# A change to a kernel

A Trainium2 kernel in raw Bass. Each change is traced through the code before it is run; then its result is given, and at the end why.

## The inputs

From the reference program:

~~~python
kernel_name = 'mk_seq_postln_d1_jaxref_r8_e2594e'
_drawn_inputs = setup_inputs
def setup_inputs(seed: int=0):
    np.random.seed(seed)
    _w = jnp.asarray
    def _L0_attn_setup():
        import jax, jax.numpy as jnp
        import numpy as np
        D = 128
        H = 16
        DH = D // H
        B, N = (4, 128)
        key = jax.random.key(seed)
        k0, k1, k2 = jax.random.split(key, 3)
        x = jax.random.normal(k0, (B, N, D), jnp.float32)
        Wkqv = jax.random.normal(k1, (H, D, 2 * D + DH), jnp.float32) * 0.02
        bkqv = jnp.zeros((H, 2 * D + DH), jnp.float32)
        Wp = jax.random.normal(k2, (D, D), jnp.float32) * 0.02
        bp = jnp.zeros((D,), jnp.float32)
        return {'x': x, 'Wkqv': Wkqv, 'bkqv': bkqv, 'Wp': Wp, 'bp': bp}
    _L0_attn_in = _L0_attn_setup()
    def _L0_ffn_setup():
        import jax, jax.numpy as jnp
        import numpy as np
        B, S, D, E, H, K = (4, 256, 128, 8, 512, 2)
        EPS = 1e-06
        def _ln(x, scale, bias):
            m = jnp.mean(x, axis=-1, keepdims=True)
            v = jnp.mean(jnp.square(x - m), axis=-1, keepdims=True)
            return (x - m) * jax.lax.rsqrt(v + EPS) * scale + bias
        key = jax.random.key(seed)
        ks = jax.random.split(key, 4)
        s1 = 1.0 / np.sqrt(D)
        s2 = 1.0 / np.sqrt(H)
        return {'x': jax.random.normal(ks[0], (B, S, D), jnp.float32), 'router_ln_scale': jnp.ones((D,), jnp.float32), 'router_ln_bias': jnp.zeros((D,), jnp.float32), 'router_w': jax.random.normal(ks[1], (E, D), jnp.float32) * s1, 'router_b': jnp.zeros((E,), jnp.float32), 'expert_ln_scale': jnp.ones((E, D), jnp.float32), 'expert_ln_bias': jnp.zeros((E, D), jnp.float32), 'w1': jax.random.normal(ks[2], (E, H, D), jnp.float32) * s1, 'b1': jnp.zeros((E, H), jnp.float32), 'w2': jax.random.normal(ks[3], (E, D, H), jnp.float32) * s2, 'b2': jnp.zeros((E, D), jnp.float32)}
    _L0_ffn_in = _L0_ffn_setup()
    _d = {'L0_attn_x': _L0_attn_in['x'], 'L0_attn_Wkqv': _L0_attn_in['Wkqv'], 'L0_attn_bkqv': _L0_attn_in['bkqv'], 'L0_attn_Wp': _L0_attn_in['Wp'], 'L0_attn_bp': _L0_attn_in['bp'], 'L0_ffn_router_ln_scale': _L0_ffn_in['router_ln_scale'], 'L0_ffn_router_ln_bias': _L0_ffn_in['router_ln_bias'], 'L0_ffn_router_w': _L0_ffn_in['router_w'], 'L0_ffn_router_b': _L0_ffn_in['router_b'], 'L0_ffn_expert_ln_scale': _L0_ffn_in['expert_ln_scale'], 'L0_ffn_expert_ln_bias': _L0_ffn_in['expert_ln_bias'], 'L0_ffn_w1': _L0_ffn_in['w1'], 'L0_ffn_b1': _L0_ffn_in['b1'], 'L0_ffn_w2': _L0_ffn_in['w2'], 'L0_ffn_b2': _L0_ffn_in['b2']}
    _x0 = _d['L0_attn_x']
    _d['L0_attn_x'] = jax.random.normal(jax.random.fold_in(jax.random.key(seed), 1), (4, 512, 128), dtype=_x0.dtype)
    del _x0
    return _d
def setup_inputs(seed=0):
    import zlib
    import numpy as np
    out = dict(_drawn_inputs(seed))
    spreads = {'L0_attn_bkqv': (0.0, 0.1),
     'L0_attn_bp': (0.0, 0.1),
     'L0_ffn_router_ln_scale': (1.0, 0.2),
     'L0_ffn_router_ln_bias': (0.0, 0.1),
     'L0_ffn_router_b': (0.0, 0.1),
     'L0_ffn_expert_ln_scale': (1.0, 0.2),
     'L0_ffn_expert_ln_bias': (0.0, 0.1),
     'L0_ffn_b1': (0.0, 0.1),
     'L0_ffn_b2': (0.0, 0.1)}
    factors = {'L0_attn_Wkqv': 2.936}
    for name, (base, spread) in spreads.items():
        noise = np.random.default_rng([zlib.crc32(name.encode()), seed]).standard_normal(out[name].shape)
        drawn = base * np.exp(spread * noise) if base else spread * noise
        out[name] = jnp.asarray(drawn.astype(out[name].dtype))
    for name, factor in factors.items():
        out[name] = (out[name] * factor).astype(out[name].dtype)
    return out
~~~

## The kernel

This version passes the check below. Parts that the changes do not touch are left out, as marked.

~~~python
from contextlib import ExitStack
import numpy as np
import concourse.bass as bass
from concourse import mybir
B, N, D = 4, 512, 128
H, DH = 16, 8
E, HID = 8, 512
P = 128
JT = N // P
NT = B * JT
T = B * N
HC = HID // P
G = H * B
# ... lines 14 to 18 left out
VC = H * DH + H
EPS_LN, EPS_MOE = 1e-5, 1e-6
MASKED = -1e30
# ... lines 22 to 33 stand in the diff
    def at(self, lag):
        return Step(self.rounds, self.r - lag)
# ... lines 36 to 48 left out
    def half(self):
        return self.rounds + self.r // (2 * B)
    @property
    def parity(self):
        return (self.r // B) % 2
FIRST_STEP, LOOP_STEP, LAST_STEP = -2, 6, G + 3
def attention_steps(eng, emit, after=lambda k: None):
# ... lines 56 to 58 left out
    rounds = G // 8 - 1
# ... lines 60 to 62 left out
    for r in range(LOOP_STEP, LAST_STEP - 8 * rounds + 1):
        emit(Step(rounds, r))
        after(8 * rounds + r)
def wait(eng, sem, value):
# ... lines 67 to 73 stand in the diff
    gates_dram = nc.dram_tensor("gates_by_expert", [E, T], f32, kind="Internal").ap()
    ctx = ExitStack()
    early = ExitStack()
    with ctx:
        def sb(name, shape, dt, stack=ctx):
            return stack.enter_context(nc.sbuf_tensor(name, shape, dt))
        def sem(name):
            return ctx.enter_context(nc.semaphore(name))
        ident = sb("ident", [P, P], f32)
        ident16 = sb("ident16", [P, P], bf16)
        future = sb("future", [P, P], bf16)
        ones = sb("ones", [P, P], f32)
# ... lines 86 to 90 left out
        xs = sb("xs", [P, NT, D], f32)
# ... lines 92 to 106 stand in the diff
        w1_lb_sum = sb("w1_lb_sum", [P, HC], f32)
        b1_s = [sb(f"b1_s{p}", [P, HC], f32) for p in range(2)]
        saT = sb("saT", [P, 2, N], f32)
        x_pre = sb("x_pre", [P, B, JT, D], f32)
# ... lines 111 to 126 left out
        m_all = sb("m_all", [P, H, 2, D], f32r, early)
        v_all = sb("v_all", [P, H, NT, VS], bf16, early)
        s_all = sb("s_all", [P, H, 1 + NT], f32, early)
# ... lines 130 to 137 left out
        o_inv = sb("o_inv", [P, 4, JT], f32, early)
# ... lines 139 to 149 stand in the diff
        p32 = sb("p32", [P, NP, SC], f32, early)
        p_hi = sb("p_hi", [P, NP, SC], f16, early)
        p_lo = sb("p_lo", [P, NP, SC], f16, early)
        t_s = [sb("t_hi", [P, 4, N], f32r, early), sb("t_lo", [P, 4, N], f32r, early)]
# ... lines 154 to 163 left out
        ps_rows = ctx.enter_context(nc.psum_tensor("ps_rows", [P, 3, 512], f32))
        ps_sT = ctx.enter_context(nc.psum_tensor("ps_sT", [P, 3, 512], f32))
        ps_t, ps_o = bank
# ... lines 167 to 176 stand in the diff
        s_sdve = sem("setup_bank_read_by_vector")
# ... lines 178 to 182 left out
        s_xbp = sem("x_plus_bp_ready")
        s_vcw = sem("vc_weights_ready")
        s_v32 = sem("v32_ready")
        s_rw = sem("router_weights_ready")
# ... lines 187 to 192 left out
        s_sT, s_exp, s_mask = sem("scoresT_ready"), sem("exp_ready"), sem("mask_ready")
# ... lines 194 to 207 stand in the diff
        s_mv = [sem(f"moments{b}_ready") for b in range(B)]
        s_rstd_z = [sem(f"rstd_of_both_norms{b}_ready") for b in range(B)]
# ... lines 210 to 212 left out
        s_pairs = sem("logits_compared")
# ... lines 214 to 225 stand in the diff
        s_h, s_g, s_hhi, s_hlo = sem("hidden_in_bank"), sem("gelu_ready"), sem("h_hi_ready"), sem("h_lo_ready")
        s_used, s_yg, s_acc = sem("hidden_units_used"), sem("y_gated"), sem("acc_ready")
        s_fT, s_fmv, s_frstd = sem("moe_out_in_bank"), sem("final_moments"), sem("final_rstd")
# ... lines 229 to 240 stand in the diff
        AFTER_POOL = {66: ["R0"], 67: ["R1", "R2"]}
# ... lines 242 to 254 left out
        class Unit:
            def __init__(self, rounds, r):
                self.rounds, self.r = rounds, r
            def ahead(self, n):
                return Unit(self.rounds, self.r + n)
# ... lines 260 to 266 left out
            def expert(self):
                return self.rounds * 2 + self.r // UNITS
            @property
            def parity(self):
                return (self.r // UNITS) % 2
            @property
            def half(self):
                return self.rounds + self.r // (2 * UNITS)
            @property
            def tile(self):
                return (self.r // HC) % B
            @property
            def chunk(self):
                return self.r % HC
# ... lines 281 to 287 stand in the diff
            for r in range(2 * UNITS):
                emit(Unit(0, r))
            rounds = E // 2 - 1
            with eng.Fori(1, rounds) as i:
# ... lines 292 to 299 left out
        def has_next(unit, n=1):
            return not isinstance(unit.rounds, int) or unit.expert + n < E
        def is_first(unit):
            return isinstance(unit.rounds, int) and unit.expert == 0
        def bank_of(name):
            if name[0] == "C":
                return banks[4 + int(name[1])]
            return mid_bank[mid_order.index(name) % 2]
        def tiles_of(bk):
# ... lines 309 to 330 stand in the diff
                h = rounds * 2 + hh
                p = hh % 2
                first = isinstance(rounds, int)
                if first:
                    sp.wait_ge(s_sact, act_done(J_B))
                    sp.wait_ge(s_sdve, dve_done(J_B - 1))
                else:
                    sp.wait_ge(s_t, h * 4 - 4)
# ... lines 339 to 345 left out
            def head_values(rounds, hh):
# ... lines 347 to 352 left out
                sp.dma_start(v_cur[p][:], v_all[:, h, :, :]).then_inc(s_v[p], 16)
# ... lines 354 to 357 left out
            with sp.Fori(1, H // 2) as i:
                for hh in range(2):
                    head(i, hh)
# ... lines 361 to 368 stand in the diff
                t0 = b * N
                sp.wait_ge(s_gTs, b + 1)
                sp.dma_start(gates_dram[:, t0:t0 + N], gatesT[:, t0:t0 + N]).then_inc(s_gdram[b], 16)
                sp.wait_ge(s_gdram[b], 16)
                for e, s_gb_e in enumerate((s_gb0, s_gb1)):
                    sp.dma_start(gate_b[e][:, t0:t0 + N], gates_dram[e, t0:t0 + N].unsqueeze(0).to_broadcast([P, N])).then_inc(s_gb_e[b], 16)
            def next_loads(unit):
                if unit.r % UNITS == 0 and has_next(unit) and not is_first(unit):
                    e = unit.expert + 1
# ... lines 378 to 385 stand in the diff
                sp.wait_ge(s_fin, b + 1)
                sp.dma_start(out[b].rearrange("(j p) d -> p j d", p=P), x_out[:, b % 2, :, :]).then_inc(s_out[b], 16)
            for b in range(B):
                sp.wait_ge(s_out[b], 16)
        @block.gpsimd
        def _(pool):
            done = [0]
            def link(ins):
                done[0] += 1
                ins.then_inc(s_pchain, 1)
                pool.wait_ge(s_pchain, done[0])
# ... lines 397 to 409 left out
            pool.affine_select(out=order[:], in_=order[:], compare_op=ALU.is_ge, fill=0.0, base=-1,
                               pattern=[[1, E], [-1, E]], channel_multiplier=0).then_inc(s_const, 1)
            ident_b = ident[:].unsqueeze(1).to_broadcast([P, JT, P])
            v4 = v32[:].rearrange("p t (h e) -> p h t e", h=H)
            def subtract_v1():
                pool.wait_ge(s_v1, 1)
                for h0 in range(0, H, 4):
                    hs = slice(h0, h0 + 4)
# ... lines 418 to 426 stand in the diff
                if s.real:
                    pool.wait_ge(s_exp, s.g + 1)
                    pool.sem_inc(s_seen, 1)
                    for at in (0, 7 * P):
# ... lines 431 to 450 left out
            def heads_output(k):
                s = k.at(4)
                if s.real:
# ... lines 454 to 459 left out
                    dst = sa_all[:, s.b * JT:(s.b + 1) * JT, :].rearrange("p j (h e) -> p j h e", h=H)[:, :, s.head, :]
# ... lines 461 to 476 left out
            def choose_experts(b):
                pool.wait_ge(s_pairs, b + 1)
                wait(pool, s_gate, b - 1)
                lg, half = logits[:, b % 2], half_kept[:, b % 2]
# ... lines 481 to 498 left out
            def gate_first_expert(b):
# ... lines 500 to 502 left out
                pool.tensor_tensor(tokens, tokens, gate_b[0][:, b * N:(b + 1) * N], ALU.mult).then_inc(s_acc, 1)
# ... lines 504 to 506 left out
            def full_step(k):
# ... lines 508 to 519 stand in the diff
            attention_steps(pool, full_step, after)
            def unit_step(unit):
# ... lines 522 to 524 left out
                if unit.r % UNITS == 2 and has_next(unit):
                    nxt = unit.ahead(UNITS)
                    bias_product(nxt.expert, nxt.half, nxt.parity)
                if unit.chunk == HC - 1 and not is_first(unit):
# ... lines 529 to 531 left out
                    wait(pool, s_acc, n)
                    pool.tensor_tensor(acc[:, tokens], acc[:, tokens], y_g[:, unit.tile % 2, :], ALU.add).then_inc(s_acc, 1)
            expert_units(pool, unit_step)
            for name in END_POOL:
                do(name)
# ... lines 537 to 563 stand in the diff
            def step(k):
                s = k.at(1)
                if s.real:
                    act.wait_ge(s_sT, s.g + 1)
                    wait(act, s_lo, s.g - NP + 1)
# ... lines 569 to 576 left out
                if s.real:
                    if s.b == 0:
                        act.wait_ge(s_s[s.parity], 16 * s.half + 16)
                    act.wait_ge(s_t, s.g + 1)
                    wait(act, s_sT, s.g - 3)
                    act.activation(t_s[0][:, s.r % 4, :], ps_t[:], ACT.Identity, bias=s_cur[s.parity][:, 0:1]).then_inc(s_thi, 1)
                s = k.at(1)
                if s.real:
# ... lines 585 to 593 stand in the diff
                act.activation(saT[:, b % 2, :], bank_of(f"A{b}"), ACT.Copy).then_inc(s_saT, 1)
            def z_hi(b):
                act.wait_ge(s_zT, b + 1)
                act.activation(xt[0][:, b * N:(b + 1) * N], bank_of(f"G{b}"), ACT.Copy).then_inc(s_zhi, 1)
# ... lines 598 to 600 left out
            def copy_gatesT(b):
                act.wait_ge(s_gT, b + 1)
                act.activation(gatesT[:, b * N:(b + 1) * N], bank_of(f"M{b}")[0:E, :], ACT.Copy).then_inc(s_gTs, 1)
            mid = {"A": copy_saT, "G": z_hi, "L": tanh_of_margins, "M": copy_gatesT}
# ... lines 605 to 612 stand in the diff
                if k == 0:
# ... lines 614 to 618 left out
            def unit_step(unit):
                work_between(unit, UNIT_ACT, {}, do)
                v = unit.ahead(W2_LAG)
                if v.real:
                    act.wait_ge(s_h, v.u + 1)
                    if v.r % UNITS == 0:
                        act.wait_ge(s_b1, v.expert + 1)
                    wait(act, s_used, v.u - NH + 1)
                    act.activation(h32[:, v.r % NH, :], hid_bank_of(v), ACT.Gelu,
                                   bias=b1_s[v.parity][:, v.chunk:v.chunk + 1]).then_inc(s_g, 1)
                    act.wait_ge(s_g, v.u + 1)
# ... lines 630 to 636 stand in the diff
            done = [0]
            def link(ins):
                done[0] += 1
                ins.then_inc(s_vchain, 1)
                dve.wait_ge(s_vchain, done[0])
# ... lines 642 to 688 stand in the diff
                    dve.wait_ge(s_rowsc, s.g + 1)
                    wait(dve, s_diag, s.g - 3)
                    for j in range(JT):
                        bk, at = R_AT[j]
# ... lines 693 to 761 left out
            mid = {"C": residual, "Z": experts_norm, "G": z_lo, "J": compare_logits, "L": gates_of_kept,
# ... lines 763 to 780 stand in the diff
                dve.wait_ge(s_lbs, e + 1)
                b1c = cols[:, C_B1:C_B1 + E * HC].rearrange("p (e c) -> p e c", e=E)[:, e, :]
                dve.tensor_tensor(b1_s[p][:], w1_lb_sum[:], b1c, ALU.add).then_inc(s_b1, 1)
# ... lines 784 to 798 stand in the diff
            def unit_step(unit):
                work_between(unit, UNIT_DVE, LAST_DVE, do)
                v = unit.ahead(W2_LAG)
                if v.real:
                    dve.wait_ge(s_hhi, v.u + 1)
                    dve.tensor_tensor(h_lo[:, v.r % NH, :], h32[:, v.r % NH, :], h_hi[:, v.r % NH, :].bitcast(f32),
                                      ALU.subtract).then_inc(s_hlo, 1)
                if unit.r < 0:
                    return
                if has_next(unit):
# ... lines 809 to 815 stand in the diff
                    dve.wait_ge(s_used, (n + 1) * HC)
                    if is_first(unit):
                        dve.tensor_scalar(acc[:, tokens], y_bank[unit.tile % 2], cols[:, C_B2:C_B2 + 1], None, ALU.add).then_inc(s_yg, 1)
# ... lines 819 to 832 left out
        def _(pe):
            def three(dst, lhs, rhs, start=True, stop=True):
                pe.matmul(dst, lhs[0], rhs[0], start=start, stop=False)
                pe.matmul(dst, lhs[0], rhs[1], start=False, stop=False)
                return pe.matmul(dst, lhs[1], rhs[0], start=False, stop=stop)
            pe.wait_ge(s_const, 1)
            for n in range(JOBS):
                if n >= 8:
# ... lines 841 to 899 stand in the diff
                    pe.wait_ge(s_thi, s.g + 1)
                    wait(pe, s_max, s.g)
                    for j in range(JT):
                        bk, at = R_AT[j]
                        dst = ps_rows[:, bk, at:at + (j + 1) * P]
# ... lines 905 to 908 left out
                if s.real:
# ... lines 910 to 913 left out
                    for j in range(JT):
                        for m in range(j + 1):
                            at = T_AT[m] + (j - m) * P
# ... lines 917 to 977 left out
            def mid(name):
# ... lines 979 to 989 left out
                else:
# ... lines 991 to 1007 stand in the diff
                        pe.wait_ge(s_w1s, v.expert + 1)
                    if is_first(v) and v.chunk == 0:
                        pe.wait_ge(s_zlo, v.tile + 1)
                    wait(pe, s_g, v.u - PH + 1)
                    c, t0 = v.chunk, v.tile * N
                    three(hid_bank_of(v), [w[:, c * P:(c + 1) * P] for w in w1_s[v.parity]], [w[:, t0:t0 + N] for w in xt]).then_inc(s_h, 1)
                if unit.r < 0:
                    return
                if unit.r % UNITS == 0:
                    pe.wait_ge(s_w2s, unit.expert + 1)
                pe.wait_ge(s_hlo, unit.u + 1)
                n = unit.expert * B + unit.tile
                if unit.chunk == 0:
                    wait(pe, s_yg, n - 1)
# ... lines 1022 to 1036 stand in the diff
    from concourse import mybir as _mybir
# ... lines 1038 to 1045 stand in the diff
    post_ln_layer(nc, *args)
    r = _run(nc, [arrays], core_ids=[0])
    return r.results[0]["out"]
~~~

## The check

Each version is built for the chip and then run in the instruction-level simulator with its race detector on. The run must end, and the outputs must be finite and agree with the reference within bounds. A version can fail by a data race, a semaphore race, a deadlock, NaN or inf, wrong values, a read of memory that it has not written, or a refusal by the build. The simulator fills memory that was never written with NaN and refuses most reads of bytes that still belong to an earlier tile. The race detector takes semaphore waits and drains, with what follows from them, as order. Queue order serves between TensorE's matmuls and transposes, except in the row-tile case below; on another engine it does not order a compute instruction's write after an earlier compute instruction's read, whatever the distance. It also counts as data races, when nothing orders them, two engines on one PSUM bank and 32-partition quadrant, reads included; two matmuls from different row tiles of one tiling mode into one bank and quadrant; and two Pool instructions in which different Q7 cores both read or both write the same 16 partitions, the cores being counted from each operand's start partition. A wait on an engine's compute instruction covers its earlier compute instructions. Most reads of SBUF or PSUM bytes last written under another tensor's name are refused, padding included.

## Change 1, to the kernel above

~~~diff
--- before.py
+++ after.py
@@ -22,12 +22,14 @@
 P_SCALE = float(np.log(64.0))
 T_AT = {0: 0, 1: 4 * P, 3: 7 * P, 2: 8 * P}
 R_AT = {3: (0, 0), 2: (1, 0), 0: (1, 3 * P), 1: (2, 0)}
-C_BK, C_BQ, C_LS, C_LB, C_B2 = 0, H, 2 * H, 2 * H + E, 2 * H + 2 * E
+C_BK, C_BQ, C_LS, C_B2 = 0, H, 2 * H, 2 * H + E
 C_B1 = C_B2 + E
-C_RLS = C_B1 + E * HC
-C_RLB = C_RLS + 1
-C_RW = C_RLB + 1
+C_RLB = C_B1 + E * HC
+C_RLS = C_RLB + 1
+C_RW = C_RLS + 1
 C_ALL = C_RW + E
+R_BV, R_BP, R_RB = 0, H * DH, H * DH + D
+R_ALL = R_RB + E
 class Step:
     def __init__(self, rounds, r):
         self.rounds, self.r = rounds, r
@@ -67,7 +69,7 @@
     if isinstance(value, int) and value <= 0:
         return
     eng.wait_ge(sem, value)
-def post_ln_layer(nc, x, wkqv, bkqv, wp, bp, rls, rlb, rw, rb, els, elb, w1, b1, w2, b2, out):
+def post_ln_layer(nc, x, xT_in, wkT_in, wqT_in, wv_in, wp_in, columns, rows, elb, w1, w1T_in, w2T_in, out):
     f32, f32r = mybir.dt.float32, mybir.dt.float32r
     bf16, f16 = mybir.dt.bfloat16, mybir.dt.float16
     ACT, ALU, AX = mybir.ActivationFunctionType, mybir.AluOpType, mybir.AxisListType
@@ -92,15 +94,16 @@
         xt = [sb("xt_hi", [P, T], f32r), sb("xt_lo", [P, T], f32r)]
         cols = sb("cols", [P, C_ALL], f32)
         rw_s = sb("rw_s", [P, E], f32)
-        rwf = sb("rwf", [P, E], f32)
         rbias = sb("rbias", [P, E], f32)
         rlb_b = sb("rlb_b", [P, P], f32)
-        vc_bias = sb("vc_bias", [P, VC + D], f32)
+        row_bias = sb("row_bias", [P, R_ALL], f32)
+        c_bias = sb("c_bias", [P, H], f32)
         wp_s = sb("wp_s", [D, D], f32)
         lb_b = sb("lb_b", [P, E, D], f32)
         sa_all = sb("sa_all", [P, NT, D], f32)
-        w1_raw = [sb(f"w1_raw{p}", [P, HC, D], f32) for p in range(2)]
-        w2_raw = [sb(f"w2_raw{p}", [D, HID], f32) for p in range(2)]
+        w1_rows = [sb(f"w1_rows{p}", [P, HC, D], f32) for p in range(2)]
+        w1_raw = [sb(f"w1_raw{p}", [D, HID], f32) for p in range(2)]
+        w2_raw = [sb(f"w2_raw{p}", [P, HC, D], f32) for p in range(2)]
         w1_s = [[sb(f"w1_{n}{p}", [D, HID], f32r) for n in ("hi", "lo")] for p in range(2)]
         w2_s = [[sb(f"w2_{n}{p}", [P, HC, D], f32r) for n in ("hi", "lo")] for p in range(2)]
         w1_lb = sb("w1_lb", [P, HC, D], f32)
@@ -139,11 +142,9 @@
         o_sum = sb("o_sum", [P, 2, JT, DH], f32, early)
         setup = ExitStack()
         v32 = sb("v32", [P, NT, H * DH], f32, setup)
-        w_raw = sb("w_raw", [D, H, 2 * D + DH], f32, setup)
         wkT = sb("wkT", [D, H, D + 1], f32, setup)
         wqT = sb("wqT", [D, H, D], f32, setup)
-        rows = sb("rows", [C_ALL, P], f32, setup)
-        row1 = sb("row1", [1, H * DH + D + E], f32, setup)
+        x_T = sb("x_T", [P, T], f32, setup)
         bias_prod = sb("bias_prod", [P, H], f32, setup)
         vc32 = sb("vc32", [P, VC], f32, setup)
         setup.close()
@@ -167,10 +168,14 @@
         banks = [ps_t[:, :], ps_o[:, :]] + [ps_rows[:, i, :] for i in range(3)] + [ps_sT[:, i, :] for i in range(3)]
         sT = ps_sT[:].rearrange("p a n -> p (a n)")[:, 0:SC]
         s_const = sem("const_ready")
-        s_rows_in = sem("small_rows_loaded")
-        s_x_in = [sem(f"x{b}_loaded") for b in range(B)]
+        s_cols_in = sem("columns_loaded")
+        s_rows_in = sem("rows_loaded")
+        s_x_in = sem("x_loaded")
+        s_xT_in = [sem(f"xT{b}_loaded") for b in range(B)]
+        s_xhi, s_xlo = sem("xT_hi_ready"), sem("xT_lo_ready")
         s_w_in = [sem(f"w{i}_loaded") for i in range(4)]
-        s_misc_in = sem("row_biases_loaded")
+        s_wv_in = sem("wv_loaded")
+        s_lb_in = sem("expert_biases_loaded")
         s_wp_in = sem("wp_loaded")
         s_fill = sem("setup_bank_filled")
         s_sact = sem("setup_bank_read_by_scalar")
@@ -194,14 +199,13 @@
         s_seen = sem("exp_seen_by_pool")
         s_hi, s_lo, s_pv, s_o = sem("p_hi_ready"), sem("p_lo_ready"), sem("pv_ready"), sem("o_saved")
         block = ctx.enter_context(nc.Block())
-        J_X, J_W, J_R, J_M, J_B, J_V = 0, 4, 12, 13, 21, 22
+        J_B, J_V = H // 2, H // 2 + 1
         JOBS = J_V + NT // 2
-        act_reads = [n < J_V and not (J_W <= n < J_R and (n - J_W) % 2) for n in range(JOBS)]
-        dve_reads = [not (J_W <= n < J_R and (n - J_W) % 2 == 0) for n in range(JOBS)]
+        X_SPLIT = (5, 6, 7, 8)
         def act_done(n):
-            return sum(act_reads[:n + 1])
+            return min(n + 1, J_V)
         def dve_done(n):
-            return sum(dve_reads[:n + 1])
+            return n + 1
         s_inv, s_osum, s_sa = sem("o_inverse_ready"), sem("o_sum_steps"), sem("sa_ready")
         s_saT_ps, s_saT = sem("saT_in_bank"), sem("saT_ready")
         s_att, s_xpre = sem("attention_out_in_bank"), sem("x_pre_ready")
@@ -214,12 +218,12 @@
         s_margin, s_tanh = sem("margins_ready"), sem("tanh_ready")
         s_gate, s_gT, s_gTs = sem("gates_ready"), sem("gatesT_in_bank"), sem("gatesT_ready")
         s_gdram = [sem(f"gates{b}_in_dram") for b in range(B)]
+        s_w1r_in = [sem(f"w1_rows_loaded{p}") for p in range(2)]
         s_w1_in = [sem(f"w1_loaded{p}") for p in range(2)]
         s_w2_in = [sem(f"w2_loaded{p}") for p in range(2)]
         s_gb0 = [sem(f"first_gates_broadcast{b}") for b in range(B)]
         s_gb1 = [sem(f"second_gates_broadcast{b}") for b in range(B)]
         s_gb = [sem(f"gates_broadcast{p}") for p in range(2)]
-        s_wT = sem("expert_weightsT_in_banks")
         s_w1s, s_w2hi, s_w2s = sem("w1_split"), sem("w2_hi_ready"), sem("w2_split")
         s_w1h = sem("w1_hi_ready")
         s_lb, s_lbs, s_b1 = sem("w1_lb_ready"), sem("w1_lb_summed"), sem("b1_ready")
@@ -229,12 +233,10 @@
         s_fin = sem("final_ready")
         s_out = [sem(f"out{b}_stored") for b in range(B)]
         UNITS = B * HC
-        PH = 2
-        hid_bank = banks[0:2]
+        PH = 4
+        hid_bank = banks[0:2] + banks[4:6]
         mid_bank = banks[2:4]
-        w_bank = banks[4:6]
         y_bank = banks[6:8]
-        setup_w_bank = banks[6:8]
         AFTER_PE = {64: ["A0"], 65: ["C0", "A1"], 66: ["C1", "A2", "C2"], 67: ["A3", "C3"]}
         AFTER_ACT = {64: ["A0"], 65: ["A1"], 66: ["A2"], 67: ["A3"]}
         AFTER_DVE = {66: ["C0"], 67: ["C1", "Z0", "C2"]}
@@ -281,7 +283,7 @@
         def hid_bank_of(unit):
             return hid_bank[unit.r % PH]
         W2_LAG = 3
-        PREP_PE, PREP_W1HI, PREP_W1LO, PREP_W2HI, PREP_W2LO, PREP_B1 = 3, 4, 5, 5, 6, 7
+        PREP_W1HI, PREP_W1LO, PREP_W2HI, PREP_W2LO, PREP_B1 = 4, 5, 5, 6, 8
         def expert_units(eng, emit):
             for r in range(-W2_LAG, 0):
                 emit(Unit(0, r))
@@ -309,22 +311,22 @@
             return bk.rearrange("p (j n) -> p j n", j=JT)
         @block.sync
         def _(sp):
-            for b in range(B):
-                sp.dma_start(xs[:, b * JT:(b + 1) * JT, :], x[b].rearrange("(j p) d -> p j d", p=P)).then_inc(s_x_in[b], 16)
-            for dst, src in ((rows[C_BK:C_BK + H], bkqv[:, 0:D]), (rows[C_BQ:C_BQ + H], bkqv[:, D:2 * D]),
-                             (rows[C_LS:C_LS + E], els), (rows[C_LB:C_LB + E], elb), (rows[C_B2:C_B2 + E], b2),
-                             (rows[C_B1:C_B1 + E * HC], b1.rearrange("e (c h) -> (e c) h", c=HC)),
-                             (rows[C_RLS:C_RLS + 1], rls.unsqueeze(0)), (rows[C_RLB:C_RLB + 1], rlb.unsqueeze(0)),
-                             (rows[C_RW:C_RW + E], rw)):
-                sp.dma_start(dst, src).then_inc(s_rows_in, 16)
-            sp.dma_start(row1[:, 0:H * DH].rearrange("p (h e) -> p h e", h=H), bkqv[:, 2 * D:].unsqueeze(0)).then_inc(s_misc_in, 16)
-            sp.dma_start(row1[:, H * DH:H * DH + D], bp.unsqueeze(0)).then_inc(s_misc_in, 16)
-            sp.dma_start(row1[:, H * DH + D:], rb.unsqueeze(0)).then_inc(s_misc_in, 16)
-            sp.dma_start(wp_s[:], wp).then_inc(s_wp_in, 16)
-            sp.dma_start(lb_b[:], elb.unsqueeze(0).to_broadcast([P, E, D])).then_inc(s_misc_in, 16)
+            sp.dma_start(cols[:], columns).then_inc(s_cols_in, 16)
+            for i in range(4):
+                sp.dma_start(wkT[:, 4 * i:4 * i + 4, :], wkT_in[:, 4 * i:4 * i + 4, :]).then_inc(s_w_in[i], 16)
+            sp.dma_start(vc32[:, 0:H * DH], wv_in).then_inc(s_wv_in, 16)
+            sp.dma_start(row_bias[:], rows.unsqueeze(0).to_broadcast([P, R_ALL])).then_inc(s_rows_in, 16)
+            sp.dma_start(xs[:], x.rearrange("b (j p) d -> p (b j) d", p=P)).then_inc(s_x_in, 16)
+            sp.dma_start(wp_s[:], wp_in).then_inc(s_wp_in, 16)
+            sp.dma_start(lb_b[:], elb.unsqueeze(0).to_broadcast([P, E, D])).then_inc(s_lb_in, 16)
             def load_weights(e, p):
-                sp.dma_start(w1_raw[p][:], w1[e].rearrange("(c h) d -> h c d", c=HC)).then_inc(s_w1_in[p], 16)
-                sp.dma_start(w2_raw[p][:], w2[e]).then_inc(s_w2_in[p], 16)
+                sp.dma_start(w1_raw[p][:], w1T_in[e]).then_inc(s_w1_in[p], 16)
+                sp.dma_start(w2_raw[p][:], w2T_in[e].rearrange("(c h) d -> h c d", c=HC)).then_inc(s_w2_in[p], 16)
+                sp.dma_start(w1_rows[p][:], w1[e].rearrange("(c h) d -> h c d", c=HC)).then_inc(s_w1r_in[p], 16)
+            def raw_weights_used(n):
+                sp.wait_ge(s_w1s, n)
+                sp.wait_ge(s_w2s, n)
+                sp.wait_ge(s_lb, n)
             load_weights(0, 0)
             load_weights(1, 1)
             def head(rounds, hh):
@@ -361,8 +363,7 @@
                     head_values(i, hh)
             def load_gates(e, p):
                 sp.dma_start(gate_b[p][:], gates_dram[e, :].unsqueeze(0).to_broadcast([P, T])).then_inc(s_gb[p], 16)
-            sp.wait_ge(s_wT, 1)
-            sp.wait_ge(s_lb, 1)
+            raw_weights_used(1)
             load_weights(2, 0)
             sp.wait_ge(s_o, G)
             for b in range(B):
@@ -378,8 +379,7 @@
                     wait(sp, s_acc, (e - 1) * B)
                     load_gates(e, 1 - unit.parity)
                 if unit.r % UNITS == 2 * HC and has_next(unit, 2) and not is_first(unit):
-                    sp.wait_ge(s_wT, unit.expert + 1)
-                    sp.wait_ge(s_lb, unit.expert + 1)
+                    raw_weights_used(unit.expert + 1)
                     load_weights(unit.expert + 2, unit.parity)
             expert_units(sp, lambda unit: next_loads(unit) if unit.r >= 0 else None)
             for b in range(B):
@@ -418,9 +418,9 @@
                     ins = pool.tensor_tensor(v4[:, hs], v4[:, hs], v_all[:, hs, :, 0:DH], ALU.subtract)
                 ins.then_inc(s_v_rest, 1)
             def bias_product(e, half, p):
-                pool.wait_ge(s_w1_in[p], 16 * half + 16)
+                pool.wait_ge(s_w1r_in[p], 16 * half + 16)
                 wait(pool, s_lbs, e)
-                pool.tensor_tensor(w1_lb[:], w1_raw[p][:], lb_b[:, e, :].unsqueeze(1).to_broadcast([P, HC, D]),
+                pool.tensor_tensor(w1_lb[:], w1_rows[p][:], lb_b[:, e, :].unsqueeze(1).to_broadcast([P, HC, D]),
                                    ALU.mult).then_inc(s_lb, 1)
             def step(k):
                 s = k.at(1)
@@ -508,12 +508,13 @@
                 step(k)
                 heads_output(k)
             def after(k):
-                if k == -1:
-                    pool.wait_ge(s_misc_in, 16 * 4)
+                if k == 2:
+                    pool.wait_ge(s_lb_in, 16)
                     bias_product(0, 0, 0)
                 if k == 3:
-                    pool.wait_ge(s_sdve, dve_done(JOBS - 1))
-                    pool.tensor_tensor(xs[:], xs[:], vc_bias[:, VC:VC + D].unsqueeze(1).to_broadcast([P, NT, D]), ALU.add).then_inc(s_xbp, 1)
+                    pool.wait_ge(s_x_in, 16)
+                    pool.wait_ge(s_rows_in, 16)
+                    pool.tensor_tensor(xs[:], xs[:], row_bias[:, R_BP:R_BP + D].unsqueeze(1).to_broadcast([P, NT, D]), ALU.add).then_inc(s_xbp, 1)
                 for name in AFTER_POOL.get(k, []):
                     do(name)
             subtract_v1()
@@ -537,27 +538,20 @@
         @block.scalar
         def _(act):
             for i in range(4):
-                act.dma_start(w_raw[:, 4 * i:4 * i + 4, :], wkqv[4 * i:4 * i + 4].rearrange("h d e -> d h e")).then_inc(s_w_in[i], 16)
-            act.wait_ge(s_const, 1)
-            for n in range(JOBS):
-                if not act_reads[n]:
-                    continue
+                act.dma_start(wqT[:, 4 * i:4 * i + 4, :], wqT_in[:, 4 * i:4 * i + 4, :]).then_inc(s_w_in[i], 16)
+            for b in range(B):
+                act.dma_start(x_T[:, b * N:(b + 1) * N], xT_in[:, b * N:(b + 1) * N]).then_inc(s_xT_in[b], 16)
+            for n in range(J_V):
                 act.wait_ge(s_fill, n + 1)
                 bk = banks[n % 8]
-                if n == J_R:
-                    ins = act.activation(cols[:], bk[:, 0:C_ALL], ACT.Copy)
-                elif n < J_W:
-                    b = n - J_X
-                    ins = act.activation(xt[0][:, b * N:(b + 1) * N], bk, ACT.Copy)
-                elif n < J_R:
-                    h0 = 4 * ((n - J_W) // 2)
-                    ins = act.activation(wkT[:, h0:h0 + 4, 0:D], bk.rearrange("p (a n) -> p a n", a=4), ACT.Copy)
-                elif n < J_B:
-                    i = n - J_M
-                    ins = act.activation(m_all[:, 2 * i:2 * i + 2, 0, :], bk.rearrange("p (a n) -> p a n", a=2)[:, :, 0:D], ACT.Copy)
+                if n < J_B:
+                    act.activation(m_all[:, 2 * n:2 * n + 2, 0, :], bk.rearrange("p (a n) -> p a n", a=2)[:, :, 0:D], ACT.Copy).then_inc(s_sact, 1)
                 else:
-                    ins = act.activation(s_all[:, :, 0], bk[:, 0:H], ACT.Copy)
-                ins.then_inc(s_sact, 1)
+                    act.activation(s_all[:, :, 0], bk[:, 0:H], ACT.Copy).then_inc(s_sact, 1)
+                if n in X_SPLIT:
+                    b = X_SPLIT.index(n)
+                    act.wait_ge(s_xT_in[b], 16)
+                    act.activation(xt[0][:, b * N:(b + 1) * N], x_T[:, b * N:(b + 1) * N], ACT.Copy).then_inc(s_xhi, 1)
             v4 = v32[:].rearrange("p t (h e) -> p h t e", h=H)
             act.wait_ge(s_v32, NT // 2)
             act.activation(v_all[:, :, :, 0:DH], v4, ACT.Copy).then_inc(s_v1, 1)
@@ -585,9 +579,9 @@
                     act.wait_ge(s_mask, s.g + 1)
                     wait(act, s_pv, s.g - NP + 1)
                     act.activation(p_hi[:, s.r % NP, :], p32[:, s.r % NP, :], ACT.Copy).then_inc(s_hi, 1)
-            def w2_hi(e, p, banks_w=w_bank):
-                act.wait_ge(s_wT, e + 1)
-                act.activation(w2_s[p][0][:], banks_w[1].rearrange("p (c n) -> p c n", c=HC), ACT.Copy).then_inc(s_w2hi, 1)
+            def w2_hi(e, half, p):
+                act.wait_ge(s_w2_in[p], 16 * half + 16)
+                act.activation(w2_s[p][0][:], w2_raw[p][:], ACT.Copy).then_inc(s_w2hi, 1)
             def copy_saT(b):
                 act.wait_ge(s_saT_ps, b + 1)
                 wait(act, s_att, b - 1)
@@ -605,8 +599,8 @@
             def do(name):
                 mid[name[0]](int(name[1]))
             def after(k):
-                if k == -2:
-                    w2_hi(0, 0, setup_w_bank)
+                if k == 3:
+                    w2_hi(0, 0, 0)
                 if k == -1:
                     act.wait_ge(s_v_rest, 1)
                     act.activation(v_all[:, :, :, DH:2 * DH], v4, ACT.Copy).then_inc(s_v1, 1)
@@ -630,7 +624,7 @@
                     act.activation(h_hi[:, v.r % NH, :], h32[:, v.r % NH, :], ACT.Copy).then_inc(s_hhi, 1)
                 if unit.r >= 0 and unit.r % UNITS == PREP_W2HI and has_next(unit):
                     nxt = unit.ahead(UNITS)
-                    w2_hi(nxt.expert, nxt.parity)
+                    w2_hi(nxt.expert, nxt.half, nxt.parity)
             expert_units(act, unit_step)
         @block.vector
         def _(dve):
@@ -642,47 +636,38 @@
             dve.wait_ge(s_const, 1)
             link(dve.tensor_copy(onesr[:], ones[:]))
             dve.memset(v_all[:, :, :, 3 * DH:VS], 1.0)
+            dve.wait_ge(s_cols_in, 16)
+            dve.tensor_tensor(bias_prod[:], cols[:, C_BK:C_BK + H], cols[:, C_BQ:C_BQ + H], ALU.mult)
+            dve.tensor_scalar(rw_s[:], cols[:, C_RW:C_RW + E], cols[:, C_RLS:C_RLS + 1], None, ALU.mult)
+            dve.tensor_copy(rlb_b[:], cols[:, C_RLB:C_RLB + 1].to_broadcast([P, P])).then_inc(s_rw, 1)
             for n in range(JOBS):
-                if not dve_reads[n]:
-                    continue
                 dve.wait_ge(s_fill, n + 1)
                 bk = banks[n % 8]
-                if n == J_R:
+                v = bk.rearrange("p (a n) -> p a n", a=2)
+                if n < J_B:
                     dve.wait_ge(s_sact, act_done(n))
-                    dve.tensor_copy(wkT[:, :, D], cols[:, C_BK:C_BK + H]).then_inc(s_sdve, 1)
-                    link(dve.tensor_tensor(bias_prod[:], cols[:, C_BK:C_BK + H], cols[:, C_BQ:C_BQ + H], ALU.mult))
-                    link(dve.tensor_scalar(rw_s[:], cols[:, C_RW:C_RW + E], cols[:, C_RLS:C_RLS + 1], None, ALU.mult))
-                    link(dve.tensor_copy(rlb_b[:], cols[:, C_RLB:C_RLB + 1].to_broadcast([P, P])))
-                    dve.tensor_copy(rwf[:], cols[:, C_RW:C_RW + E]).then_inc(s_rw, 1)
-                elif n < J_W:
-                    b = n - J_X
-                    dve.wait_ge(s_sact, act_done(n))
-                    dve.tensor_tensor(xt[1][:, b * N:(b + 1) * N], bk, xt[0][:, b * N:(b + 1) * N].bitcast(f32),
-                                      ALU.subtract).then_inc(s_sdve, 1)
-                elif n < J_R:
-                    h0 = 4 * ((n - J_W) // 2)
-                    dve.tensor_copy(wqT[:, h0:h0 + 4, :], bk.rearrange("p (a n) -> p a n", a=4)).then_inc(s_sdve, 1)
-                elif n < J_B:
-                    i = n - J_M
-                    v = bk.rearrange("p (a n) -> p a n", a=2)
-                    dve.wait_ge(s_sact, act_done(n))
-                    dve.tensor_copy(vc32[:, H * DH + 2 * i:H * DH + 2 * i + 2], v[:, :, D])
-                    dve.tensor_tensor(m_all[:, 2 * i:2 * i + 2, 1, :], v[:, :, 0:D],
-                                      m_all[:, 2 * i:2 * i + 2, 0, :].bitcast(f32), ALU.subtract).then_inc(s_sdve, 1)
+                    ins = dve.tensor_copy(vc32[:, H * DH + 2 * n:H * DH + 2 * n + 2], v[:, :, D])
+                    if n == J_B - 1:
+                        ins.then_inc(s_vcw, 1)
+                    dve.tensor_tensor(m_all[:, 2 * n:2 * n + 2, 1, :], v[:, :, 0:D],
+                                      m_all[:, 2 * n:2 * n + 2, 0, :].bitcast(f32), ALU.subtract).then_inc(s_sdve, 1)
                 elif n == J_B:
                     dve.wait_ge(s_sact, act_done(n))
-                    dve.tensor_copy(rbias[:], bk[:, H + VC + D:H + VC + D + E])
-                    dve.tensor_copy(vc_bias[:], bk[:, H:H + VC + D]).then_inc(s_sdve, 1)
-                    for i in range(4):
-                        dve.wait_ge(s_w_in[i], 16)
-                    dve.tensor_copy(vc32[:, 0:H * DH].rearrange("p (h e) -> p h e", h=H), w_raw[:, :, 2 * D:]).then_inc(s_vcw, 1)
+                    dve.wait_ge(s_rows_in, 16)
+                    dve.tensor_tensor(rbias[:], bk[:, 2 * H:2 * H + E], row_bias[:, R_RB:R_RB + E], ALU.add)
+                    dve.tensor_copy(c_bias[:], bk[:, H:2 * H]).then_inc(s_sdve, 1)
+                    dve.wait_ge(s_sdve, dve_done(n))
                 else:
                     i = n - J_V
-                    v = bk.rearrange("p (a n) -> p a n", a=2)
                     dve.tensor_tensor(v32[:, 2 * i:2 * i + 2, :], v[:, :, 0:H * DH],
-                                      vc_bias[:, 0:H * DH].unsqueeze(1).to_broadcast([P, 2, H * DH]), ALU.add).then_inc(s_v32, 1)
+                                      row_bias[:, R_BV:R_BV + H * DH].unsqueeze(1).to_broadcast([P, 2, H * DH]), ALU.add).then_inc(s_v32, 1)
                     dve.tensor_tensor(s_all[:, :, 1 + 2 * i:3 + 2 * i].rearrange("p h a -> p a h"), v[:, :, H * DH:VC],
-                                      vc_bias[:, H * DH:VC].unsqueeze(1).to_broadcast([P, 2, H]), ALU.add).then_inc(s_sdve, 1)
+                                      c_bias[:].unsqueeze(1).to_broadcast([P, 2, H]), ALU.add).then_inc(s_sdve, 1)
+                if n in X_SPLIT:
+                    b = X_SPLIT.index(n)
+                    dve.wait_ge(s_xhi, b + 1)
+                    dve.tensor_tensor(xt[1][:, b * N:(b + 1) * N], x_T[:, b * N:(b + 1) * N], xt[0][:, b * N:(b + 1) * N].bitcast(f32),
+                                      ALU.subtract).then_inc(s_xlo, 1)
             def step(k):
                 s = k.at(-1)
                 if s.real:
@@ -763,18 +748,17 @@
                    "U": last_residual, "V": last_norm}
             def do(name):
                 mid[name[0]](int(name[1]))
-            def w1_hi(e, p, banks_w=w_bank):
-                dve.wait_ge(s_wT, e + 1)
-                dve.tensor_scalar(w1_s[p][0][:], banks_w[0], scale_of(e), None, ALU.mult).then_inc(s_w1h, 1)
-            def w1_lo(e, p, banks_w=w_bank):
+            def w1_hi(e, half, p):
+                dve.wait_ge(s_w1_in[p], 16 * half + 16)
+                dve.tensor_scalar(w1_s[p][0][:], w1_raw[p][:], scale_of(e), None, ALU.mult).then_inc(s_w1h, 1)
+            def w1_lo(e, half, p):
                 dve.wait_ge(s_w1h, e + 1)
-                dve.scalar_tensor_tensor(w1_s[p][1][:], banks_w[0], scale_of(e), w1_s[p][0][:].bitcast(f32),
+                dve.scalar_tensor_tensor(w1_s[p][1][:], w1_raw[p][:], scale_of(e), w1_s[p][0][:].bitcast(f32),
                                          op0=ALU.mult, op1=ALU.subtract).then_inc(s_w1s, 1)
-            def w2_lo(e, p, banks_w=w_bank):
+            def w2_lo(e, half, p):
                 dve.wait_ge(s_w2hi, e + 1)
-                dve.tensor_tensor(w2_s[p][1][:], banks_w[1].rearrange("p (c n) -> p c n", c=HC), w2_s[p][0][:].bitcast(f32),
-                                  ALU.subtract).then_inc(s_w2s, 1)
-            def hidden_bias(e, p):
+                dve.tensor_tensor(w2_s[p][1][:], w2_raw[p][:], w2_s[p][0][:].bitcast(f32), ALU.subtract).then_inc(s_w2s, 1)
+            def hidden_bias(e, half, p):
                 dve.wait_ge(s_lb, e + 1)
                 wait(dve, s_b1, e)
                 dve.tensor_reduce(w1_lb_sum[:], w1_lb[:], AX.X, ALU.add).then_inc(s_lbs, 1)
@@ -784,15 +768,13 @@
             def scale_of(e):
                 return cols[:, C_LS + e:C_LS + e + 1] if isinstance(e, int) else cols[:, C_LS:C_LS + E][:, bass.ds(e, 1)]
             def after(k):
-                if k == -2:
-                    w1_hi(0, 0, setup_w_bank)
-                    w1_lo(0, 0, setup_w_bank)
-                    w2_lo(0, 0, setup_w_bank)
+                for at, job in ((2, w1_hi), (3, w1_lo), (4, w2_lo), (5, hidden_bias)):
+                    if k == at:
+                        job(0, 0, 0)
                 if k == 0:
                     dve.wait_ge(s_v1, 2)
                     v4 = v32[:].rearrange("p t (h e) -> p h t e", h=H)
                     dve.tensor_tensor(v_all[:, :, :, 2 * DH:3 * DH], v4, v_all[:, :, :, DH:2 * DH], ALU.subtract).then_inc(s_v_all, 1)
-                    hidden_bias(0, 0)
                 for name in AFTER_DVE.get(k, []):
                     do(name)
             attention_steps(dve, step, after)
@@ -809,7 +791,7 @@
                     nxt = unit.ahead(UNITS)
                     for at, job in ((PREP_W1HI, w1_hi), (PREP_W1LO, w1_lo), (PREP_W2LO, w2_lo), (PREP_B1, hidden_bias)):
                         if unit.r % UNITS == at:
-                            job(nxt.expert, nxt.parity)
+                            job(nxt.expert, nxt.half, nxt.parity)
                 if unit.chunk == HC - 1:
                     n = unit.expert * B + unit.tile
                     tokens = slice(unit.tile * N, (unit.tile + 1) * N)
@@ -841,59 +823,29 @@
                     pe.wait_ge(s_sact, act_done(n - 8))
                     pe.wait_ge(s_sdve, dve_done(n - 8))
                 bk = banks[n % 8]
-                if n == J_R:
-                    pe.wait_ge(s_rows_in, 16 * 9)
-                    ins = pe.transpose(bk[:, 0:C_ALL], rows[:], ident[0:C_ALL, 0:C_ALL])
-                elif n < J_W:
-                    b = n - J_X
-                    pe.wait_ge(s_x_in[b], 16)
-                    for j in range(JT):
-                        ins = pe.transpose(bk[:, j * P:(j + 1) * P], xs[:, b * JT + j, :], ident[:])
-                elif n < J_R:
-                    i = n - J_W
-                    pe.wait_ge(s_w_in[i // 2], 16)
-                    for a in range(4):
-                        ins = pe.transpose(bk[:, a * D:(a + 1) * D], w_raw[:, 4 * (i // 2) + a, (i % 2) * D:(i % 2 + 1) * D], ident[:])
-                elif n < J_B:
-                    i = n - J_M
-                    pe.wait_ge(s_sact, act_done(J_W + 2 * (i // 2)))
-                    pe.wait_ge(s_sdve, dve_done(J_R))
+                if n < J_B:
+                    if n % 2 == 0:
+                        pe.wait_ge(s_w_in[n // 2], 32)
                     for a in range(2):
-                        ins = pe.matmul(bk[:, a * 256:a * 256 + D + 1], wqT[:, 2 * i + a, :], wkT[:, 2 * i + a, :], start=True, stop=True)
+                        ins = pe.matmul(bk[:, a * 256:a * 256 + D + 1], wqT[:, 2 * n + a, :], wkT[:, 2 * n + a, :], start=True, stop=True)
                 elif n == J_B:
+                    pe.wait_ge(s_rw, 1)
                     for h in range(H):
                         pe.matmul(bk[:, h:h + 1], wkT[:, h, 0:D], cols[:, C_BQ + h:C_BQ + h + 1], start=True, stop=True)
-                    pe.wait_ge(s_misc_in, 16 * 4)
-                    pe.wait_ge(s_rw, 1)
-                    pe.matmul(bk[:, H:H + H * DH], ones[0:1, :], row1[:, 0:H * DH], start=True, stop=True)
-                    pe.matmul(bk[:, H + H * DH:H + VC], ones[:], bias_prod[:], start=True, stop=True)
-                    pe.matmul(bk[:, H + VC:H + VC + D], ones[0:1, :], row1[:, H * DH:H * DH + D], start=True, stop=True)
-                    rbk = bk[:, H + VC + D:H + VC + D + E]
-                    pe.matmul(rbk, ones[0:1, :], row1[:, H * DH + D:], start=True, stop=False)
-                    ins = pe.matmul(rbk, rlb_b[:], rwf[:], start=False, stop=True)
+                    pe.matmul(bk[:, H:2 * H], ones[:], bias_prod[:], start=True, stop=True)
+                    ins = pe.matmul(bk[:, 2 * H:2 * H + E], rlb_b[:], cols[:, C_RW:C_RW + E], start=True, stop=True)
                 else:
                     i = n - J_V
                     if i == 0:
+                        pe.wait_ge(s_wv_in, 16)
                         pe.wait_ge(s_vcw, 1)
+                    pe.wait_ge(s_xlo, 2 * i // JT + 1)
                     for a in range(2):
                         t = 2 * i + a
                         for part in range(2):
                             ins = pe.matmul(bk[:, a * 256:a * 256 + VC], xt[part][:, t * P:(t + 1) * P].bitcast(f32), vc32[:],
                                             start=(part == 0), stop=(part == 1))
                 ins.then_inc(s_fill, 1)
-            def transpose_weights(e, half, p, banks_w=w_bank):
-                pe.wait_ge(s_w1_in[p], 16 * half + 16)
-                pe.wait_ge(s_w2_in[p], 16 * half + 16)
-                wait(pe, s_w1s, e)
-                wait(pe, s_w2s, e)
-                for c in range(HC):
-                    pe.transpose(banks_w[0][:, c * P:(c + 1) * P], w1_raw[p][:, c, :], ident[:])
-                for c in range(HC):
-                    ins = pe.transpose(banks_w[1][:, c * P:(c + 1) * P], w2_raw[p][:, c * P:(c + 1) * P], ident[:])
-                ins.then_inc(s_wT, 1)
-            pe.wait_ge(s_sdve, dve_done(JOBS - 7))
-            transpose_weights(0, 0, 0, setup_w_bank)
-            pe.wait_ge(s_sdve, dve_done(JOBS - 5))
             def step(k):
                 s = k.at(-1)
                 if s.real:
@@ -991,17 +943,15 @@
                     pe.wait_ge(s_max, G)
                 stage[name[0]](int(name[1]), bank_of(name))
             def after(k):
-                if k == -2:
-                    pe.wait_ge(s_sdve, dve_done(JOBS - 1))
-                if k == -1:
-                    pe.wait_ge(s_w1s, 1)
-                    pe.wait_ge(s_w2s, 1)
                 for name in AFTER_PE.get(k, []):
                     mid(name)
+            pe.wait_ge(s_sdve, dve_done(JOBS - 1))
             attention_steps(pe, step, after)
             pe.wait_ge(s_o, G)
             def unit_step(unit):
                 work_between(unit, UNIT_PE, LAST_PE, mid)
+                if isinstance(unit.rounds, int) and unit.u == -1:
+                    pe.wait_ge(s_xpre, B)
                 v = unit.ahead(W2_LAG)
                 if v.real:
                     if v.r % UNITS == 0:
@@ -1022,15 +972,29 @@
                 ins = three(y_bank[unit.tile % 2], [w[:, unit.chunk, :] for w in w2_s[unit.parity]],
                             [w[:, unit.r % NH, :] for w in (h_hi, h_lo)], start=(unit.chunk == 0), stop=(unit.chunk == HC - 1))
                 ins.then_inc(s_used, 1)
-                if unit.r % UNITS == PREP_PE and has_next(unit):
-                    nxt = unit.ahead(UNITS)
-                    transpose_weights(nxt.expert, nxt.half, nxt.parity)
             expert_units(pe, unit_step)
             for name in END_PE:
                 mid(name)
-_INS = ["L0_attn_x", "L0_attn_Wkqv", "L0_attn_bkqv", "L0_attn_Wp", "L0_attn_bp", "L0_ffn_router_ln_scale",
-        "L0_ffn_router_ln_bias", "L0_ffn_router_w", "L0_ffn_router_b", "L0_ffn_expert_ln_scale",
-        "L0_ffn_expert_ln_bias", "L0_ffn_w1", "L0_ffn_b1", "L0_ffn_w2", "L0_ffn_b2"]
+def lay_out(i):
+    wkqv, bkqv = i["L0_attn_Wkqv"], i["L0_attn_bkqv"]
+    wk, wq, wv = wkqv[:, :, 0:D], wkqv[:, :, D:2 * D], wkqv[:, :, 2 * D:]
+    bk, bq, bv = bkqv[:, 0:D], bkqv[:, D:2 * D], bkqv[:, 2 * D:]
+    columns = [bk.T, bq.T, i["L0_ffn_expert_ln_scale"].T, i["L0_ffn_b2"].T, i["L0_ffn_b1"].reshape(E * HC, P).T,
+               i["L0_ffn_router_ln_bias"][:, None], i["L0_ffn_router_ln_scale"][:, None], i["L0_ffn_router_w"].T]
+    return {
+        "x": i["L0_attn_x"],
+        "xT": i["L0_attn_x"].reshape(T, D).T,
+        "wkT": np.concatenate([wk.transpose(2, 0, 1), bk.T[:, :, None]], axis=2),
+        "wqT": wq.transpose(2, 0, 1),
+        "wv": wv.transpose(1, 0, 2).reshape(D, H * DH),
+        "wp": i["L0_attn_Wp"],
+        "columns": np.concatenate(columns, axis=1),
+        "rows": np.concatenate([bv.reshape(-1), i["L0_attn_bp"], i["L0_ffn_router_b"]]),
+        "expert_ln_bias": i["L0_ffn_expert_ln_bias"],
+        "w1": i["L0_ffn_w1"],
+        "w1T": i["L0_ffn_w1"].transpose(0, 2, 1),
+        "w2T": i["L0_ffn_w2"].transpose(0, 2, 1),
+    }
 def kernel(**inputs):
     import numpy as _np
     import concourse.bacc as _bacc
@@ -1038,8 +1002,8 @@
     from concourse.bass_utils import run_bass_kernel_spmd as _run
     nc = _bacc.Bacc("TRN2", target_bir_lowering=False, num_devices=1)
     arrays, args = {}, []
-    for name in _INS:
-        a = _np.ascontiguousarray(inputs[name])
+    for name, a in lay_out({n: _np.asarray(v) for n, v in inputs.items()}).items():
+        a = _np.ascontiguousarray(a)
         arrays[f"in_{name}"] = a
         args.append(nc.dram_tensor(f"in_{name}", a.shape, _mybir.dt.from_np(a.dtype), kind="ExternalInput").ap())
     args.append(nc.dram_tensor("out", (B, N, D), _mybir.dt.float32, kind="ExternalOutput").ap())
~~~

### Trace

1. The hunks, in order.
 - Constants: C_LB is dropped and C_RLB/C_RLS are swapped. Offsets become C_BQ=16, C_LS=32, C_B2=40, C_B1=48, C_RLB=80, C_RLS=81, C_RW=82, C_ALL=90; new R_BV=0, R_BP=128, R_RB=256, R_ALL=264.
 - Buffers: rwf, vc_bias, w_raw, rows and row1 go. row_bias, c_bias, w1_rows and x_T arrive; w1_raw and w2_raw change shape.
 - Semaphores: s_cols_in, s_xT_in, s_xhi, s_xlo, s_wv_in, s_lb_in and s_w1r_in are new; s_wT and s_misc_in go.
 - Jobs: 30 shrink to 17 (J_B=8, J_V=9), with X_SPLIT (5,6,7,8).
 - PSUM: PH 2 to 4, hid_bank = banks 0,1,4,5; the weight banks go.
 - SP: loads of host-prepared layouts, and raw_weights_used.
 - Pool: bias_product reads w1_rows; the x+bp add waits on loads only.
 - ACT and DVE: setup jobs, and weight splits read from SBUF.
 - PE: transposes go, waits move, and a wait on s_xpre is added at u=-1.
 - Host: lay_out.

2. Layouts. `columns` has widths 16+16+8+8+32+1+1+8 = 90, in offset order. b1 reshaped to (32,128) and transposed gives column e*4+c, as `"p (e c) -> p e c"` reads. `rows` is 128+128+8 = 264. `wk.transpose(2,0,1)` is [e,h,d], what the old transpose of `w_raw[:, h, 0:D]` produced, and bk.T fills column D, giving width 129. xT is [128,2048] with token b*512+n. In `"b (j p) d -> p (b j) d"`, b steps 65536 = 4 times the j step 16384, so the pair merges. w1T_in[e] is [128,512] and w2T_in[e] is [512,128], matching w1_raw and w2_raw. All agree.

3. Setup semaphores. s_w_in[i] receives 16 from SP (wkT) and 16 from ACT (wqT); PE waits for 32 at n=0,2,4,6, chunk n//2 covering heads 2n to 2n+3. Can a partial sum pass? No, 32 is both full counts, as the Trainium skill (DMA page) requires. n=1,3,5,7 use the other half of the same chunks.

4. Bank rotation. ACT reads jobs 0..8, so `min(n + 1, J_V)` matches one increment each; DVE increments s_sdve once per job, so `n + 1` matches. Job 8 reuses bank 0 after s_sact>=1 and s_sdve>=1; job 16 reuses it after 9 and 9. On shared jobs DVE reads after `s_sact, act_done(n)`, so there is no ACT/DVE meeting on a bank. Job 8's bank holds columns 0:16, 16:32 and 32:40, all written by start/stop matmuls. The PSUM page says first_mm clears bits, not data, so earlier columns survive.

5. Setup operands. bias_prod, rw_s and rlb_b lost their links. None reads another's output, and the last increments s_rw, which PE awaits before job 8; that wait covers the earlier two and, through DVE's s_cols_in, cols. DVE writes vc32 columns 128..143 over n=0..7, with s_vcw on the n=7 copy; the DMA writes 0..127 under s_wv_in. PE waits on both at i=0. DVE reads c_bias at n=9 after its own `dve.wait_ge(s_sdve, dve_done(n))` = 9, on the instruction that wrote c_bias; rbias is earlier on that queue. row_bias: DVE waits s_rows_in at n=8 and Pool at k=3.

6. x split. At n=5..8 ACT waits s_xT_in[b], writes xt[0] and increments s_xhi; DVE waits b+1 and writes xt[1], reaching s_xlo 1..4. PE jobs i=0,1 need 1, i=4,5 need 3, i=7 needs 4. Could PE block the supplier? Jobs 0..8 need no s_xlo, so all four splits proceed. ACT lost its s_const wait, but its first s_fill follows PE's `pe.wait_ge(s_const, 1)`.

7. Overlaid memory. Setup sizes are v32 8192, wkT 8256, wqT 8192, x_T 8192, bias_prod 64 and vc32 576: 33472 bytes, against about 43.7 KB before. p32, p_hi and p_lo lie over them. Is x_T or vc32 overwritten while read? PE now waits `s_sdve, dve_done(JOBS - 1)` = 17 before any attention step, and ACT writes t_hi only after s_t>=1 from PE. Hence all DVE reads and PE's own reads are finished; ACT's x_T reads precede s_xhi, which DVE awaited. v32 stays first in the region, its later readers unchanged. Persistent growth is 4096+1056+64 minus 32+1088+32 = 4064 bytes; the full total cannot be formed because declarations are left out.

8. First expert. DVE runs w1_hi at k=2, w1_lo at 3, w2_lo at 4 and hidden_bias at 5; ACT runs w2_hi at 3, Pool bias_product at 2. All lie below LOOP_STEP=6. Does w2_lo at 4 deadlock against ACT at 3? ACT's step 3 needs results of DVE steps no later than 3 as far as printed, so s_w2hi arrives. s_lb similarly needs Pool only through k=2. Pool's add to xs at k=3 lost its s_sdve wait, but PE no longer reads xs.

9. Raw buffer reuse. load_weights(e+2) waits for e+1 on s_w1s, s_w2s and s_lb. w1_lo follows w1_hi, w2_lo follows ACT's w2_hi through s_w2hi, and s_lb covers Pool's w1_rows read. Each earlier s_w1_in, s_w2_in and s_w1r_in waiter has therefore passed before the next 16. half is e//2: e=0,1 wait 16; e=2,3 wait 32; e=7 waits 64.

10. Split weight reuse is the dangerous spot, since s_wT formerly proved PE was past expert e-1. During expert e, r=4, DVE writes w1_s of the parity used by e-1. Before it, the same unit_step waits s_hhi for unit (e,7), which follows s_g, then s_h for that unit. PE issues that hidden matmul in step (e,4), after all second matmuls through (e,3), including the last of e-1. MATMULs complete in program order, as the Trainium skill's TensorE page states. So PE's reads of both weight sets are done. ACT at r=5 waited s_h for (e,8), stronger still. The old DVE reads of the hi parts are before PE's s_w1s/s_w2s waits. PREP_B1=8 still precedes ACT's s_b1 need at r=13.

11. Hidden banks. Unit u waits s_g>=u-3, so bank r%4 is free of gelu u-4; 16 units per expert keep the phase. C0..C3 use banks 4..7. v.r=2 writes bank 4 in step u=-1, after `pe.wait_ge(s_xpre, B)`, which means four residual reads are finished; v.r=3 writes bank 5 later. Earlier v.r=0,1 use banks 0,1, with ps_o protected by s_o>=G. Other mid work stays in banks 2,3 and y in 6,7.

12. Does the s_xpre wait close a cycle? DVE does C0 at 66, then C1 and C2 at 67; PE issues C3 at 67. The UNIT_DVE table placing C3 is left out. At u=-3 and -2 PE still supplies hidden units 0 and 1, so C3 on DVE anywhere through u=-1 is reached, as work_between precedes the s_hhi wait. Only C3 at u>=0 would hang; no printed line places it there.

13. Nothing printed fails. The riskiest access is the overwrite of w1_s/w2_s without s_wT, closed by the `dve.wait_ge(s_hhi, v.u + 1)` chain to s_h; next is bank 4, closed by s_xpre. The remaining doubt is the unseen position of C3 and the unformed space total. The forecast is a pass.

Verdict before the run: it passes the check (chance of passing: 84 in 100).

### Result

The version passed the check.

## Why change 1 passed

A near version failed with a data race:

~~~text
RaceCondition: Single-core race (core 0)
READ(c_bias) without proper synchronization with prior op WRITE(c_bias) which is DVE instruction #26, but this READ is only synchronized with DVE instructions through #22.
Prior Instruction I-2004 : DVE TensorCopy out=[dt.float32@c_bias_set:[[16, 128], [1, 16]]] in=[dt.float32@bank0_set+16:[[512, 128], [1, 16]]]  update:S[setup_bank_read_by_vector]++1
Current Instruction I-2009 : DVE TensorTensor out=[dt.float32@s_all_set+1:[[272, 128], [1, 2], [17, 16]]] in=[dt.float32@bank1_set+128:[[512, 128], [256, 2], [1, 16]], dt.float32@c_bias_set:[[16, 128], [0, 2], [1, 16]]] op=AluOpType.add  update:S[setup_bank_read_by_vector]++1
~~~

From that version to this one:

~~~diff
--- before.py
+++ after.py
@@ -202,11 +202,9 @@
         J_B, J_V = H // 2, H // 2 + 1
         JOBS = J_V + NT // 2
-        act_reads = [n < J_V for n in range(JOBS)]
-        dve_reads = [True] * JOBS
         X_SPLIT = (5, 6, 7, 8)
         def act_done(n):
-            return sum(act_reads[:n + 1])
+            return min(n + 1, J_V)
         def dve_done(n):
-            return sum(dve_reads[:n + 1])
+            return n + 1
         s_inv, s_osum, s_sa = sem("o_inverse_ready"), sem("o_sum_steps"), sem("sa_ready")
         s_saT_ps, s_saT = sem("saT_in_bank"), sem("saT_ready")
@@ -659,4 +657,5 @@
                     dve.tensor_tensor(rbias[:], bk[:, 2 * H:2 * H + E], row_bias[:, R_RB:R_RB + E], ALU.add)
                     dve.tensor_copy(c_bias[:], bk[:, H:2 * H]).then_inc(s_sdve, 1)
+                    dve.wait_ge(s_sdve, dve_done(n))
                 else:
                     i = n - J_V
@@ -945,10 +944,7 @@
                 stage[name[0]](int(name[1]), bank_of(name))
             def after(k):
-                if k == -2:
-                    pe.wait_ge(s_sdve, dve_done(JOBS - 1))
                 for name in AFTER_PE.get(k, []):
                     mid(name)
-            pe.wait_ge(s_sact, act_done(J_B))
-            pe.wait_ge(s_sdve, dve_done(J_V))
+            pe.wait_ge(s_sdve, dve_done(JOBS - 1))
             attention_steps(pe, step, after)
             pe.wait_ge(s_o, G)
~~~

The place that could most easily have broken is the new `c_bias`. DVE writes it at `n == J_B` with `dve.tensor_copy(c_bias[:], bk[:, H:2 * H]).then_inc(s_sdve, 1)` and reads it in the very next job as `c_bias[:].unsqueeze(1).to_broadcast([P, 2, H])`. Both run on VectorE, so only a wait or an explicit drain orders the read after the write. `dve.wait_ge(s_sdve, dve_done(n))` with n = 8 waits for 9 increments, and the ninth is the copy's own.

The near version lacks that wait. Its message names the pair: the `TensorCopy` into `c_bias_set` from `bank0_set+16`, and the `TensorTensor` reading `bank1_set+128` and `c_bias_set`; the read is "only synchronized with DVE instructions through #22" while the write is #26. The next `s_fill` wait could not help: before filling bank 1 for job 9, PE waits on DVE for `dve_done(1)`, the first `s_xlo` and `s_vcw`, and the latest of these is `s_vcw`, on job 7's copy, before the `c_bias` write.

The rule comes from the message and from the skill's VectorE page: the DRAIN does not make a same-engine read-after-write safe.

Of the other differing lines, the rewritten `act_done` and `dve_done` return the same counts, and the rest move PE's wait for `dve_done(JOBS - 1)` = 17 before `attention_steps` and drop the wait for `s_sact`, `act_done(J_B)`, that stood there. The near version waited there for `dve_done(J_V)` = 10 and took 17 only after k = -2. The message does not test that part.

On a chip. No chip run of this version is shown, and a pass in the simulator leaves that open.

The trace in hindsight. The forecast was right. Step 5 decided it: it found the `c_bias` read in job 9 and closed it with the wait for 9, the line the near version lacks. Step 7 rests on the moved wait for 17.

In step 10, PE does issue unit (e,7)'s hidden matmul in step (e,4), after all second matmuls through (e,3).

The pass settles, for the simulator, the doubts left on omitted lines: C3's place in UNIT_DVE (step 12), the space total (step 7) and ACT's early steps (step 8).

To carry over. When a setup rewrite lets one VectorE instruction read a buffer that a nearby earlier VectorE instruction wrote, look for a wait that covers the writer's own increment or that of a later VectorE compute instruction, or for an explicit drain, and check that a cross-engine wait in between is not merely for an older job.
